# A change to a kernel

A Trainium2 kernel in raw Bass. Each change is traced through the code before it is run; then its result is given, and at the end why.

## The inputs

From the reference program:

~~~python
kernel_name = 'mk_sandwich_d2_jaxref_r8_966fe1'
~~~

The reference program's inputs, by name, type and shape:

~~~text
L0_attn_hidden_states: float32 [2, 512, 512]
L0_attn_W_in: float32 [2048, 512]
L0_attn_conv_w: float32 [1024, 4]
L0_attn_conv_b: float32 [1024]
L0_attn_W_x: float32 [64, 1024]
L0_attn_W_dt: float32 [1024, 32]
L0_attn_b_dt: float32 [1024]
L0_attn_A_log: float32 [1024, 16]
L0_attn_D: float32 [1024]
L0_attn_W_out: float32 [512, 1024]
L0_ffn_gate_qweight: int32 [64, 1376]
L0_ffn_gate_scales: float16 [4, 1376]
L0_ffn_gate_zeros: int32 [4, 172]
L0_ffn_up_qweight: int32 [64, 1376]
L0_ffn_up_scales: float16 [4, 1376]
L0_ffn_up_zeros: int32 [4, 172]
L0_ffn_down_qweight: int32 [172, 512]
L0_ffn_down_scales: float16 [11, 512]
L0_ffn_down_zeros: int32 [11, 64]
L1_attn_Wq: float32 [512, 16, 32]
L1_attn_bq: float32 [16, 32]
L1_attn_Wk: float32 [512, 16, 1]
L1_attn_bk: float32 [16, 1]
L1_attn_Wv: float32 [512, 16, 1]
L1_attn_bv: float32 [16, 1]
L1_ffn_gate_w: float32 [512, 8]
L1_ffn_up_w: float32 [512, 1024]
L1_ffn_down_w: float32 [1024, 512]
L1_ffn_fc1_w: float32 [512, 256]
L1_ffn_fc2_w: float32 [256, 512]
L1_ffn_expert_w: float32 [256, 256]
L1_ffn_ln_gamma: float32 [512]
L1_ffn_ln_beta: float32 [512]
~~~

## The kernel

This version passes the check below. Parts that the changes do not touch are left out, as marked.

~~~python
import numpy as np
import concourse.bass as bass
from concourse import mybir
from contextlib import ExitStack
F32 = mybir.dt.float32
F16 = mybir.dt.float16
F32R = mybir.dt.float32r
I32 = mybir.dt.int32
ALU = mybir.AluOpType
ACT = mybir.ActivationFunctionType
AX = mybir.AxisListType
P = 128
NB = 2
L = 512
NT = L // P
H = 512
KH = H // P
DIN = 1024
DC = DIN // P
NS = 16
R = 32
KCONV = 4
# ... lines 23 to 34 left out
GN = NS // SG
QP = GN * KH // 2
NCH = NB * DC
NPAIR = NCH * QP
SZ = 2 * KH * P + H
SLOTS = 4
BIG = 1e30
TINY = 1e-20
EPS = 1e-5
EPS16 = float(np.float16(1e-5))
EPS_RMS = 1e-6
# ... lines 46 to 54 stand in the diff
def dve_c(i):
# ... lines 56 to 70 stand in the diff
        (11, 3): [("wr", 0)], (12, 1): [("wr", 1)], (12, 2): [("wr", 2)], (12, 3): [("wr", 3)],
        (13, 0): [("tr", "ffn", 0, 0)], (13, 1): [("tr", "ffn", 0, 1)], (13, 3): [("tr", "ffn", 0, 2)],
        (14, 0): [("tr", "ffn", 0, 3)],
        (14, 1): [("part", 0)], (14, 2): [("part", 1)], (14, 3): [("part", 2)], (15, 1): [("part", 3)]}
# ... lines 75 to 86 stand in the diff
    for cc in range(NCH):
        for s in range(GN):
            if item in side_work(cc, s):
                return cc * QP + 2 * s
    return None
# ... lines 92 to 98 stand in the diff
    items += [("out", 1, t) for t in range(NT)]
    for i in range(IC):
        items += [("g", 0, i), ("u", 0, i)]
        if i >= TURN_FIRST:
            items += [("tr", "ffn", 1, i - TURN_FIRST)]
    for i in range(IC):
        items += [("g", 1, i), ("u", 1, i)]
        if i == 4:
            items += [("tr", "att", 0, t) for t in range(NT)]
        if i == 5:
            items += [("qkv", 0)]
        if i == 9:
            items += [("tr", "moe", 0, t) for t in range(NT)]
    for b in range(NB):
        items += [("lt", b), ("routed", b, 0), ("logits", b)]
        items += [("routed", b, t) for t in range(1, NT)]
        for i in range(MI):
            items += [("up", b, i)]
            if b == 0 and i == 1:
                items += [("tr", "att", 1, t) for t in range(NT)]
            if b == 0 and i == 2:
                items += [("qkv", 1)]
            if b == 0 and i == MI - 1:
                items += [("tr", "moe", 1, t) for t in range(NT)]
    return {item: n for n, item in enumerate(items)}
def ln_order():
    groups = [("ssm", 1), ("out", 0), ("ffn", 0), ("out", 1), ("ffn", 1)]
# ... lines 126 to 132 left out
    groups += [("ssm", 0)]
    return {g: n for n, g in enumerate(groups)}
def build(nc, x_in, ident_in, meanmat_in, shift_in, shifts_in, w_in, conv_in, par_in, alog_in, wx_in, wdt_in,
# ... lines 136 to 138 left out
    LN = ln_order()
    NG = len(LN)
    XN = {}
    for item in WORK:
        if item[0] == "tr":
            XN[item[1:]] = len(XN)
    bc_dram = nc.dram_tensor("bc_scratch", [NB, 2 * NS, L], F32).ap()
    rep_dram = nc.dram_tensor("rep_scratch", [2, NCH, P, L], F32).ap()
    c_dram = nc.dram_tensor("c_scratch", [IC, 2, SZ], F16).ap()
    wr_dram = nc.dram_tensor("wr_scratch", [H, H], F32).ap()
    with ExitStack() as ctx:
# ... lines 150 to 162 left out
        mv = at("mv", 17, [NG, NT, 2])
        std = at("std", 18, [NG, NT])
        rstd = at("rstd", 18.5, [NG, NT])
# ... lines 166 to 173 left out
        snmr = at("snmr", 26.96875, [NT])
        asum = at("asum", 19, [NT])
        avar = at("avar", 19.03125, [NT])
        nmean = at("nmean", 19.0625, [NT])
# ... lines 178 to 181 left out
        wx = at("wx", 20, [DC, 64])
# ... lines 183 to 194 left out
        u1 = at("u1", 139, [DC, L])
# ... lines 196 to 212 left out
        ssm = at("ssm", 199, [L])
# ... lines 214 to 309 left out
        rep_stored = sem("rep_stored")
# ... lines 311 to 320 left out
        work_ready = sem("work_ready")
# ... lines 322 to 324 left out
        std_ready = sem("std_ready")
# ... lines 326 to 330 left out
        u_ready = sem("u_ready")
# ... lines 332 to 360 left out
        gate_done = sem("gate_done")
        out_done = sem("out_done")
        nmr_ready = sem("nmr_ready")
        snmr_ready = sem("snmr_ready")
# ... lines 365 to 400 left out
        def bank(item):
            return psum[:, RING + ring(item)[0], :]
        def taken_sem(item):
            return taken[ring(item)[0]]
        def wait_work(eng, item):
            eng.wait_ge(work_ready, WORK[item] + 1)
        def wait_taken(eng, item):
            eng.wait_ge(taken_sem(item), ring(item)[1] + 1)
# ... lines 409 to 414 left out
        def _(sp_):
            def load(dst, src, s):
                sp_.dma_start(dst, src).then_inc(s, 16)
            def spread(src, k):
# ... lines 419 to 424 left out
            def load_wx(h):
                part = slice(h * DIN // 4, (h + 1) * DIN // 4)
# ... lines 427 to 450 left out
            def store_bc(b):
                sp_.wait_ge(ssmn_ready, b + 1)
                sp_.dma_start(bc_dram[b], ssmn[R:R + 2 * NS, :]).then_inc(bc_stored, 16)
# ... lines 454 to 461 left out
            def load_b(b, n):
                if b:
                    sp_.wait_ge(bmul_done, (DC - 1) * QP + 2 * n + 1)
                load(bc[:, n, :], bc_dram[b:b + 1, SG * n:SG * (n + 1), :].broadcast_to([P // SG, SG, L]), ld_b[b][n])
            def load_c(b, n):
                if b:
                    wait_c(sp_, (DC - 1) * QP + 2 * n + 1)
                a = NS + SG * n
                load(bc[:, GN + n, :], bc_dram[b:b + 1, a:a + SG, :].broadcast_to([P // SG, SG, L]), ld_c[b][n])
            def store_rep(cc):
                sp_.wait_ge(dut_ready, 2 * cc - 1)
                sp_.dma_start(rep_dram[1, cc], (du1 if cc == 1 else du_t)[:]).then_inc(rep_stored, 16)
                sp_.wait_ge(dut_ready, 2 * cc)
                sp_.dma_start(rep_dram[0, cc], (dt1_log if cc == 1 else dt_t)[:]).then_inc(rep_stored, 16)
                sp_.wait_ge(rep_stored, 32 * cc)
            def load_rep(cc):
                if cc >= 2:
                    sp_.wait_ge(exp_done, (cc - 1) * QP)
                for k in range(KH):
                    load(rep_dt[:, cc % 2, k, :], spread(rep_dram[0, cc], k), ld_rdt[cc % 2])
                if cc >= 2:
                    sp_.wait_ge(bmul_done, (cc - 1) * QP - 1)
# ... lines 484 to 516 left out
            wait_taken(sp_, ("gate", 1, DC - 1))
# ... lines 518 to 535 left out
            sp_.wait_ge(y_taken, NCH)
# ... lines 537 to 551 left out
            load(moe_w["gate"][0][:], gate_in.rearrange("p (c k) -> p c k", c=KH), ld_att)
# ... lines 553 to 570 left out
        def _(pe):
# ... lines 572 to 575 left out
            def turn(layer, b, t, src):
                item = ("tr", layer, b, t)
# ... lines 578 to 582 left out
                last.then_inc(work_ready, 1)
            def product(item, parts, rows=P, cols=slice(0, L)):
                for n, (lhsT, rhs) in enumerate(parts):
                    last = pe.matmul(bank(item)[0:rows, cols], lhsT, rhs, start=(n == 0), stop=(n == len(parts) - 1))
                return last
            def halves(w_hi, w_lo, v_hi, v_lo):
                return [(w_hi, v_hi), (w_lo, v_hi), (w_hi, v_lo)]
            def x_part(b, c):
# ... lines 591 to 599 left out
                product(item, parts).then_inc(work_ready, 1)
            def ssm_first(c):
                pe.wait_ge(u_ready, c + 1)
                last = pe.matmul(psum[0:2 * R, 0, :], wx[:, c, :], u0[:, c, :], start=(c == 0), stop=(c == DC - 1))
                if c == DC - 1:
# ... lines 605 to 613 stand in the diff
                    pe.matmul(psum[0:2 * R, 1, :], meanmat[0:2 * R, :], sq[0:2 * R, :], start=True, stop=True)\
                        .then_inc(ms_ready, 1)
                else:
                    item = ("ms", 1)
                    start(item)
                    product(item, [(meanmat[0:2 * R, :], sq[0:2 * R, :])], rows=2 * R).then_inc(work_ready, 1)
            def dt_part(cc):
# ... lines 621 to 624 left out
                product(item, [(wdt[0:2 * R + 1, c * P:(c + 1) * P], ssmn[0:2 * R + 1, :])]).then_inc(work_ready, 1)
            def gate_part(b, c):
                item = ("gate", b, c)
                start(item)
                product(item, [(w_g[:, k, c * P:(c + 1) * P], xT[:, k, :]) for k in range(KH)])\
                    .then_inc(work_ready, 1)
            def turn_fc1(k):
# ... lines 632 to 636 left out
                last.then_inc(work_ready, 1)
            def w1_part(m):
# ... lines 639 to 642 left out
                product(item, [(expw[:, k, m * P:(m + 1) * P], fc1t[:, k, :]) for k in range(LAT)])\
                    .then_inc(work_ready, 1)
            def wr_part(h):
# ... lines 646 to 649 left out
                product(item, [(w1t[:, m, h * P:(h + 1) * P], fc2w[:, m, :]) for m in range(LAT)])\
                    .then_inc(work_ready, 1)
# ... lines 652 to 659 left out
            def out_partial(t):
                item = ("part", t)
                pe.wait_ge(y_taken, DC + parts_of(t))
                start(item)
                product(item, [(u0[:, c, t * P:(t + 1) * P], wout[:, c, :]) for c in range(parts_of(t))])\
                    .then_inc(work_ready, 1)
            def out_part(b, t):
                item = ("out", b, t)
                start(item)
                product(item, [(gated[b][:, c, t * P:(t + 1) * P], wout[:, c, :])
                               for c in range(parts_of(t) * b, DC)])\
                    .then_inc(work_ready, 1)
            def qkv_part(b):
                pe.wait_ge(ld_att, 16 * 7)
                pe.wait_ge(wq_done, 2)
                for t in range(NT):
                    wait_taken(pe, ("tr", "att", b, t))
                start(("qkv", b))
                for t in range(NT):
                    last = product(("qkv", b), [(xTa[b][:, k, t * P:(t + 1) * P], wqkv[:, k, :]) for k in range(KH)],
                                   cols=slice(t * QKV, (t + 1) * QKV))
                last.then_inc(work_ready, 1)
# ... lines 682 to 686 left out
            for t in range(NT):
                turn("ssm", 0, t, xn)
                keep_clock(2 if t < NT - 1 else 6)
            for t in range(NT):
                wait_taken(pe, ("tr", "ssm", 0, t))
            def spread_one(src, k, out):
                rows = slice(k * P // KH, (k + 1) * P // KH)
                return pe.matmul(out, sel[rows].rearrange("p d j -> p (d j)"), src[rows, :], start=True, stop=True)
# ... lines 695 to 698 left out
            def spread_du(k):
                item = ("spread", k)
                start(item)
                spread_one(du_t, k, bank(item)).then_inc(work_ready, 1)
            def gate_half(b, c, h):
                item = ("gate", b, c)
# ... lines 705 to 709 left out
                if h == 1:
                    last.then_inc(work_ready, 1)
# ... lines 712 to 728 left out
            gate_half(0, 0, 1)
            pe.wait_ge(sel_ready, 1)
            wait_taken(pe, ("dt", 0))
            spread_dt_half(0)
            pe.wait_ge(du0_ready, 1)
            spread_one(du_t, 0, psum[:, Y_BANK, :])
# ... lines 735 to 742 stand in the diff
                b, c = divmod(cc, DC)
                for s in range(GN):
                    for item in side_work(cc, s):
                        if item[0] == "dt":
                            dt_part(item[1])
                        if item[0] == "tr":
                            turn(*item[1:], xn)
                        if item[0] == "part":
# ... lines 751 to 757 left out
                        if item[0] == "x":
                            if item[2] == 0:
                                for t in range(NT):
                                    wait_taken(pe, ("tr", "ssm", 1, t))
                            x_part(*item[1:])
                        if item[0] == "cv":
                            conv_part(item[2])
                        if item[0] == "ssm":
                            ssm_second()
                        if item[0] == "ms":
                            ms_part(1)
                        if item[0] == "gate":
                            gate_part(*item[1:])
                        if item[0] == "out":
                            pe.wait_ge(ld_wout, 16)
                            pe.wait_ge(y_taken, DC)
                            out_part(*item[1:])
# ... lines 775 to 780 stand in the diff
                                             start=True, stop=False)
                        last.then_inc(diag_used, 1)
                    i = cc * QP + 2 * s
                    if cc == 0 and s == 0:
                        pe.wait_ge(stk_ready, 1)
                    wait_c(pe, i + 1)
# ... lines 787 to 790 left out
            pe.wait_ge(y_taken, NCH)
            for t in range(NT):
                out_part(1, t)
            for b in range(NB):
                for t in range(NT):
                    wait_taken(pe, ("tr", "ffn", b, t))
                def down(i):
# ... lines 798 to 804 left out
                    for t in range(NT):
                        cols = slice(t * P, (t + 1) * P)
# ... lines 807 to 811 left out
                for i in range(IC):
# ... lines 813 to 815 left out
                    for j, name in enumerate("gu"):
# ... lines 817 to 819 left out
                        for kk in range(KH):
                            w = slice((2 * kk + j) * P, (2 * kk + j + 1) * P)
                            parts += halves(gu_hi[:, i, w], gu_lo[:, i, w], xf_hi[b][:, kk, :],
                                            xf_lo[b][:, kk, :])
                        product(item, parts).then_inc(work_ready, 1)
# ... lines 825 to 843 left out
            for b in range(NB):
                for t in range(NT):
                    wait_taken(pe, ("tr", "moe", b, t))
# ... lines 847 to 851 left out
                product(("lt", b), parts, rows=NE).then_inc(work_ready, 1)
                mw_ready(1, KH)
                for t in range(NT):
# ... lines 855 to 861 left out
                    product(item, parts).then_inc(work_ready, 1)
                    if t == 0:
# ... lines 864 to 868 left out
                        last.then_inc(work_ready, 1)
# ... lines 870 to 898 left out
                for i in range(MI):
# ... lines 900 to 904 left out
                    product(item, parts).then_inc(work_ready, 1)
# ... lines 906 to 925 left out
        def _(dve):
            n_chain = [0]
            def link(ins):
                n_chain[0] += 1
                ins.then_inc(dve_chain, 1)
                dve.wait_ge(dve_chain, n_chain[0])
            def stats(group, tiles):
# ... lines 933 to 935 left out
                link(last)
                for j in range(len(tiles)):
                    last = dve.bn_aggr(mv[:, n, j, :], bst[:, j, :])
                last.then_inc(stats_ready, 1)
                dve.wait_ge(stats_ready, n + 1)
            def inv_std(group, tiles):
                n = LN[group]
                dve.wait_ge(std_ready, n + 1)
            def mean_of(group, j):
                return mv[:, LN[group], j, 0:1]
            def rstd_of(group, j):
                return rstd[:, LN[group], j:j + 1]
            def x_tiles(b):
                return [x[:, b * NT + t, :] for t in range(NT)]
            def norm_tile(layer, b, t, dst):
                n = XN[(layer, b, t)]
                if n >= 2:
                    back = [k for k, v in XN.items() if v == n - 2][0]
                    wait_work(dve, ("tr",) + back)
                dve.tensor_scalar(dst[:, n % 2, :], x[:, b * NT + t, :], mean_of((layer, b), t),
                                  rstd_of((layer, b), t), ALU.subtract, ALU.mult).then_inc(xn_ready, 1)
            def conv(b, c):
# ... lines 958 to 960 left out
                for j in range(1, KCONV):
                    last = dve.scalar_tensor_tensor(a[:, j:], src[:, 0:L - j],
                                                    convw[:, c, KCONV - 1 - j:KCONV - j], a[:, j:],
                                                    ALU.mult, ALU.add)
                    if j < KCONV - 1:
                        link(last)
# ... lines 967 to 970 left out
            def scan(i):
                two = slice(2 * (i % 2), 2 * (i % 2) + 2)
# ... lines 973 to 981 left out
                dve.tensor_tensor_scan(h, a, dbu[:, i % DBS].rearrange("p e t -> p (e t)"), 0.0, ALU.mult, ALU.add)\
                    .then_inc(scan_done, 1)
            def times_c(i):
                n = i % QP // 2
                two = slice(2 * (i % 2), 2 * (i % 2) + 2)
                dve.wait_ge(scan_done, i + 1)
                if i % (DC * QP) < QP:
                    dve.wait_ge(ld_c[i // (DC * QP)][n], 16)
                free_hc(i)
                dve.tensor_tensor(hc[:, i % HCS], psum[:, two, :],
                                  bc[:, GN + n, :].unsqueeze(1).broadcast_to([P, 2, L]), ALU.mult)\
                    .then_inc(cmul_done, 1)
            def dt_sum(cc):
                item = ("dt", cc)
                dve.wait_ge(sp_ready, cc + 1)
                dve.scalar_tensor_tensor(dt_t[:], bank(item), 0.0, dt_t[:], ALU.max, ALU.add)\
                    .then_inc(taken_sem(item), 1)
# ... lines 999 to 1005 stand in the diff
                dve.wait_ge(rr_ready, b + 1)
                root = bank(("ms", 1)) if b else psum[:, 1, :]
                dve.tensor_tensor(ssmn[0:64, :], ssm[0:64, :], root[0:64, :], ALU.mult).then_inc(ssmn_ready, 1)
                if b:
                    dve.wait_ge(ssmn_ready, 2)
                    dve.nop().then_inc(taken_sem(("ms", 1)), 1)
# ... lines 1012 to 1016 left out
            def scaled(i):
# ... lines 1018 to 1021 left out
                dve.tensor_tensor(w32[i % SLOTS][:], z, sc, ALU.mult).then_inc(w32_done, 1)
# ... lines 1023 to 1028 left out
            def low_turned(b, tiles=range(NT)):
                for t in tiles:
                    item = ("tr", "ffn", b, t)
                    cols = slice(t * P, (t + 1) * P)
# ... lines 1033 to 1035 left out
            def low_moe(b):
                for t in range(NT):
                    item = ("tr", "moe", b, t)
                    cols = slice(t * P, (t + 1) * P)
# ... lines 1040 to 1044 left out
            def first_of(t):
                dve.wait_ge(ld_xt[t], 16)
                link(dve.bn_stats(bst[:, t, :], x[:, t, :]))
                dve.bn_aggr(mv[:, LN[("ssm", 0)], t, :], bst[:, t, :]).then_inc(first_stats, 1)
            def first_norm(t):
                dve.wait_ge(first_stats, t + 1)
                dve.wait_ge(first_std, t + 1)
                norm_tile("ssm", 0, t, xn)
# ... lines 1053 to 1060 left out
            for t in range(NT):
                item = ("tr", "ssm", 0, t)
                cols = slice(t * P, (t + 1) * P)
# ... lines 1064 to 1067 left out
            dve.memset(wdt[R:2 * R, :], 0.0).then_inc(bias_ready, 1)
            dve.wait_ge(ld_ident, 16)
            link(dve.tensor_reduce(sel1[:], ident[:].rearrange("p (k d) -> p d k", k=KH), AX.X, ALU.add))
            dve.tensor_copy(sel[:], sel1[:].unsqueeze(2).broadcast_to([P, P // SG, SG])).then_inc(sel_ready, 1)
            dve.tensor_reduce(mask[:], ident[:].rearrange("p (d j) -> p j d", j=SG), AX.X, ALU.add)
            link(dve.tensor_reduce(stk[:], ident[:].rearrange("p (d j) -> p d j", j=SG), AX.X, ALU.add))
            def zero_points(words, rows, width, raw, done):
                n = width // 8
                link(dve.tensor_tensor(raw[0:rows, :].rearrange("p (a b) -> p a b", b=8),
                                       words[0:rows, :].unsqueeze(2).broadcast_to([rows, n, 8]),
                                       shifts[0:rows, :].unsqueeze(1).broadcast_to([rows, n, 8]),
                                       ALU.logical_shift_right))
                link(dve.tensor_scalar(raw[0:rows, :], raw[0:rows, :], 15, None, ALU.bitwise_and))
                dve.tensor_scalar(done[0:rows, :], raw[0:rows, :], 1.0, None, ALU.add).then_inc(z_done, 1)
            def own_decay():
                flat = am4[:].rearrange("p k c n -> p (k c n)").rearrange("p (m j) -> p m j", j=SG)
                link(dve.tensor_tensor(flat,
                                       al4[:].rearrange("p k c n -> p (k c n)").rearrange("p (m j) -> p m j", j=SG),
                                       mask[:].unsqueeze(1).broadcast_to([P, KH * DC * GN, SG]), ALU.mult))
# ... lines 1087 to 1098 left out
            link(dve.tensor_copy(ssm[0:64, :], psum[0:64, 0, :]))
# ... lines 1100 to 1102 left out
            dve.tensor_scalar(aneg[:], aneg[:], -1.0, -TINY, ALU.mult, ALU.min).then_inc(a_ready, 1)
            dve.wait_ge(ld_x1, 16)
            stats(("ssm", 1), x_tiles(1))
            dt_sum(0)
            wait_taken(dve, ("dt", 0))
            dve.tensor_tensor(du_t[:], dt_t[:], u0[:, 0, :], ALU.mult).then_inc(du0_ready, 1)
            dve.wait_ge(spread_done, 1)
            dve.tensor_copy(rep_dt[:, 0, 1, 1:], psum[:, 1, 1:]).then_inc(spread_dt[0], 1)
            wait_work(dve, ("spread", 1))
            dve.wait_ge(ld_b[0][0], 16)
            dve.tensor_tensor(dbu[:, 0], psum[:, Y_BANK:Y_BANK + 2, :],
                              bc[:, 0, :].unsqueeze(1).broadcast_to([P, 2, L]), ALU.mult).then_inc(first_dbu, 1)
            dve.wait_ge(z_stored, 64)
            for i in range(NPAIR):
                cc, q = divmod(i, QP)
                scan(i)
                if not on_pool(i):
# ... lines 1120 to 1132 stand in the diff
                    if i == pair_of(("tr", "ffn", 0, t)) + 3:
                        low_turned(0, [t])
            unpack(0)
            unpack(1)
            take_y(NCH - 1)
            def ffn_times(b, i):
# ... lines 1139 to 1143 left out
                dve.tensor_tensor(it[:, k % 2, :], sg[:, k % 2, :], bank(("u", b, i)), ALU.mult)\
# ... lines 1145 to 1153 left out
            def ffn_stats16(b):
                dve.wait_ge(y16_done, NT * (b + 1))
                n = LN[("ffn16", b)]
                for t in range(NT):
                    last = dve.bn_stats(bst[:, t, :], y16[:, t, :])
                link(last)
                for t in range(NT):
                    last = dve.bn_aggr(mv[:, n, t, :], bst[:, t, :])
                link(last)
                link(dve.tensor_copy(m16[:, b, :, :], mv[:, n, :, :]))
                dve.tensor_scalar(ve16[:, b, :, 0], m16[:, b, :, 1], EPS16, None, ALU.add).then_inc(stats_ready, 1)
            def ffn_inv16(b):
                n = LN[("ffn16", b)]
                dve.wait_ge(std_ready, n + 1)
                link(dve.reciprocal(rstd[:, n, :], ve16[:, b, :, 1]))
            def ffn_add16(b, t):
                n = LN[("ffn16", b)]
                link(dve.tensor_scalar(d16[:], y16[:, t, :], m16[:, b, t, 0:1], None, ALU.subtract))
                link(dve.tensor_scalar(n16[:], d16[:], rstd[:, n, t:t + 1], None, ALU.mult))
                link(dve.tensor_tensor(x[:, b * NT + t, :], x[:, b * NT + t, :], n16[:], ALU.add))
            full = [P, NT, DH, DH]
            def att_scores(b):
# ... lines 1176 to 1183 left out
                link(dve.tensor_tensor(sc[:], q_b, k_b, ALU.mult))
                link(dve.tensor_reduce(smax[:], sc[:], AX.X, ALU.max))
                dve.tensor_tensor(sc[:], sc[:], smax[:].unsqueeze(3).broadcast_to(full), ALU.subtract)\
                    .then_inc(s_ready, 1)
            def att_values(b):
# ... lines 1189 to 1191 left out
                link(dve.tensor_tensor(sc[:], pr[:], v_b, ALU.mult))
                dve.tensor_reduce(num[:], sc[:], AX.X, ALU.add)
                link(dve.reciprocal(den[:], den[:]))
                link(dve.tensor_tensor(num[:], num[:], den[:], ALU.mult))
                stats(("atto", b), [num[:, t, :] for t in range(NT)])
            def att_add(b):
                group = ("atto", b)
# ... lines 1199 to 1233 left out
            def add_partial(t):
                item = ("out", 1, t)
                wait_work(dve, item)
                wait_taken(dve, ("part", t))
# ... lines 1238 to 1326 left out
            def moe_affine(b, tiles=range(NT)):
                for t in tiles:
                    y = rt[b][:, t, :]
                    group = ("moei", b, t)
# ... lines 1331 to 1334 left out
            def moe_norm(b, tiles=range(NT)):
                for t in tiles:
                    y = rt[b][:, t, :]
                    group = ("moeo", b, t)
# ... lines 1339 to 1345 left out
            for i in range(MI):
# ... lines 1347 to 1352 left out
                if i == 6:
                    inv_std(("moe", 1), NT)
# ... lines 1355 to 1383 left out
        def _(act):
            n_chain = [0]
            def link(ins):
                n_chain[0] += 1
                ins.then_inc(act_chain, 1)
                act.wait_ge(act_chain, n_chain[0])
            def root(group, tiles):
                n = LN[group]
                act.wait_ge(stats_ready, n + 1)
                link(act.activation(std[:, n, 0:tiles], mv[:, n, 0:tiles, 1], ACT.Ln, bias=epst[:, 0:1]))
                act.activation(rstd[:, n, 0:tiles], std[:, n, 0:tiles], ACT.Exp, scale=-0.5)\
                    .then_inc(std_ready, 1)
            def root16(b):
                act.wait_ge(stats_ready, LN[("ffn16", b)] + 1)
                act.activation(ve16[:, b, :, 1], ve16[:, b, :, 0], ACT.Sqrt).then_inc(std_ready, 1)
            def take_turned(layer, b, t, dst):
                item = ("tr", layer, b, t)
                wait_work(act, item)
                act.copy(dst[:, :, t * P:(t + 1) * P], bank(item).rearrange("p (k t) -> p k t", k=KH))\
                    .then_inc(taken_sem(item), 1)
            def keep_gate(b, c):
# ... lines 1405 to 1413 stand in the diff
                part = slice(4 * h, 4 * h + 4)
                for c in range(4 * h, 4 * h + 4):
                    wait_taken(act, ("x", 1, c))
                act.activation(u1[:, part, :], u1[:, part, :], ACT.Silu).then_inc(u_ready, 1)
            def conv_tap(b, c):
                item = ("x", b, c)
                wait_work(act, item)
                act.activation(u[b][:, c, :], bank(item), ACT.Identity, bias=par[:, 0, c:c + 1],
                               scale=convw[:, c, KCONV - 1:KCONV]).then_inc(conv_ready, 1)
# ... lines 1423 to 1426 left out
            def conv_diagonals(c):
# ... lines 1428 to 1430 left out
                for k in range(KCONV):
                    last = act.activation(cdiag[c % 2][:, k, :], ident[:], ACT.Identity, scale=convw[:, c, k:k + 1])
                last.then_inc(cdiag_ready, 1)
            def take_conv(c):
                item = ("x", 1, c)
                act.wait_ge(cv_ready, c + 1)
                act.activation(u1[:, c, :], bank(item), ACT.Identity, bias=par[:, 0, c:c + 1])\
                    .then_inc(taken_sem(item), 1)
            def conv_silu(c):
                wait_taken(act, ("x", 0, c))
                act.activation(u0[:, c, :], u0[:, c, :], ACT.Silu).then_inc(u_ready, 1)
            def square(b):
# ... lines 1443 to 1445 left out
                else:
                    item = ("ssm", 1)
                    wait_work(act, item)
                    act.copy(ssm[0:64, :], bank(item)[0:64, :]).then_inc(sq_taken, 1)
# ... lines 1450 to 1453 left out
            def inv_rms(b):
                if b:
                    wait_work(act, ("ms", 1))
                    mean = bank(("ms", 1))[0:64, :]
# ... lines 1458 to 1460 left out
                link(act.activation(rr[0:64, :], mean, ACT.Ln, bias=epst[0:64, 1:2]))
                act.activation(mean, rr[0:64, :], ACT.Exp, scale=-0.5).then_inc(rr_ready, 1)
            def sp_abs(cc):
                item = ("dt", cc)
                wait_work(act, item)
                if cc > 1:
                    act.wait_ge(rep_stored, 32 * (cc - 1))
                link(act.activation(dt_t[:], bank(item), ACT.Abs))
            def sp_exp(cc):
                link(act.activation(dt_t[:], dt_t[:], ACT.Exp, scale=-1.0))
            def sp_log(cc):
                act.activation(dt_t[:], dt_t[:], ACT.Ln, bias=1.0).then_inc(sp_ready, 1)
            def d_matrix(cc):
                if cc:
                    act.wait_ge(diag_used, cc)
                act.activation(diag[:], ident[:], ACT.Identity, scale=par[:, 2, cc % DC:cc % DC + 1])\
# ... lines 1477 to 1483 left out
            def decay(i):
                cc, q = divmod(i, QP)
# ... lines 1486 to 1493 left out
                for e in range(2):
                    k = 2 * (q % 2) + e
                    last = act.activation(psum[:, 2 * (i % 2) + e, :], rep_dt[:, cc % 2, k, :], ACT.Exp,
                                          scale=aneg[:, k, c, n:n + 1])
                last.then_inc(exp_done, 1)
            def take_out(t):
                item = ("out", 0, t)
                wait_work(act, item)
                act.activation(obuf[0][:, t, :], bank(item), ACT.Identity, accum_out=asum[:, t:t + 1])\
                    .then_inc(taken_sem(item), 1)
            def take_partial(t):
# ... lines 1505 to 1512 stand in the diff
                act.activation(xn[:, n % 2, :], x[:, NT + t, :], ACT.Identity, bias=snmr[:, t:t + 1],
                               scale=rstd[:, LN[("ssm", 1)], t:t + 1]).then_inc(xn_ready, 1)
            def sums(t):
                act.wait_ge(out_done, t + 1)
                link(act.activation(spare[:], x[:, t, :], ACT.Identity, accum_out=asum[:, t:t + 1]))
            def less_mean():
                link(act.activation(nmean[:], asum[:], ACT.Copy, scale=-1.0 / H))
            def squares(group, t, tile):
                ins = act.activation(spare[:], tile, ACT.Square, bias=nmean[:, t:t + 1], accum_out=avar[:, t:t + 1])
                if t < NT - 1:
                    link(ins)
                else:
                    ins.then_inc(stats_ready, 1)
            def own_root(group, dst, done):
                n = LN[group]
                act.wait_ge(stats_ready, n + 1)
                link(act.activation(std[:, n, 0:NT], avar[:], ACT.Ln, bias=epst[:, 0:1], scale=1.0 / H))
                act.activation(rstd[:, n, 0:NT], std[:, n, 0:NT], ACT.Exp, scale=-0.5).then_inc(std_ready, 1)
                act.wait_ge(std_ready, n + 1)
                for t in range(NT):
                    ins = act.activation(dst[:, t:t + 1], nmean[:, t:t + 1], ACT.Copy, scale=rstd[:, n, t:t + 1])
                ins.then_inc(done, 1)
            def norm_ffn(t):
                n = XN[("ffn", 0, t)]
                back = [k for k, v in XN.items() if v == n - 2][0]
                wait_work(act, ("tr",) + back)
                act.wait_ge(fnmr_ready, 1)
                act.activation(xn[:, n % 2, :], x[:, t, :], ACT.Identity, bias=fnmr[:, t:t + 1],
                               scale=rstd[:, LN[("ffn", 0)], t:t + 1]).then_inc(xn_ready, 1)
            def norm_out(b, t):
                act.wait_ge(nmr_ready, b + 1)
                act.activation(obuf[b][:, t, :], obuf[b][:, t, :], ACT.Identity, bias=(nmr1 if b else nmr)[:, t:t + 1],
                               scale=rstd[:, LN[("out", b)], t:t + 1]).then_inc(on_ready, 1)
            def norm_ffn_last(t):
                act.wait_ge(fnmr_ready, 2)
                act.activation(obuf[1][:, t, :], x[:, NT + t, :], ACT.Identity, bias=fnmr1[:, t:t + 1],
                               scale=rstd[:, LN[("ffn", 1)], t:t + 1]).then_inc(xn_ready, 1)
            def high_turned(b, tiles=range(NT)):
                for t in tiles:
                    item = ("tr", "ffn", b, t)
# ... lines 1553 to 1557 left out
            def high_x(t):
                item = ("tr", "ssm", 0, t)
# ... lines 1560 to 1565 left out
            def first_root(t):
                n = LN[("ssm", 0)]
                act.wait_ge(first_stats, t + 1)
                link(act.activation(std[:, n, t:t + 1], mv[:, n, t, 1:2], ACT.Ln, bias=epst[:, 0:1]))
                act.activation(rstd[:, n, t:t + 1], std[:, n, t:t + 1], ACT.Exp, scale=-0.5).then_inc(first_std, 1)
# ... lines 1571 to 1597 left out
            sp_abs(0)
            sp_exp(0)
            sp_log(0)
            wait_work(act, ("dt", 1))
            link(act.activation(dt1_log[:], bank(("dt", 1)), ACT.Abs))
            act.activation(dt1_pos[:], bank(("dt", 1)), ACT.Relu).then_inc(taken_sem(("dt", 1)), 1)
            keep_gate(0, 0)
            link(act.activation(dt1_log[:], dt1_log[:], ACT.Exp, scale=-1.0))
# ... lines 1606 to 1609 left out
            def spread_du_copy(k):
                item = ("spread", k)
# ... lines 1612 to 1632 left out
            spread_dt_copy(3)
            decay(1)
            act.wait_ge(first_dbu, 1)
            act.copy(rep_du[:, 0, 0, :], psum[:, Y_BANK, :])
            spread_du_copy(1)
            for i in range(NPAIR):
# ... lines 1639 to 1664 stand in the diff
                    if i == pair_of(("tr", "ffn", 0, t)) + 3:
                        high_turned(0, [t])
                    if i == pair_of(("part", t)) + 4:
                        take_partial(t)
                for k in range(LAT):
                    if i == pair_of(("ft", k)) + 3:
                        take_fc1t(k)
                    if i == pair_of(("w1", k)) + 3:
                        take_w1(k)
                for h in range(KH):
                    if i == pair_of(("wr", h)) + 3:
                        take_wr(h)
                for c in range(DC):
                    if i == pair_of(("cv", 1, c)) + 4:
                        take_conv(c)
                    if i == pair_of(("x", 1, c)) + (3 if c else 4):
                        conv_diagonals(c)
# ... lines 1682 to 1704 stand in the diff
                if i == last + 4:
                    wait_taken(act, ("out", 0, NT - 1))
                    less_mean()
                    squares(("out", 0), 0, obuf[0][:, 0, :])
                    squares(("out", 0), 1, obuf[0][:, 1, :])
                if i == last + 5:
# ... lines 1711 to 1721 left out
                if i in (pair_of(("out", 0, NT - 1)) + 8, pair_of(("out", 0, NT - 1)) + 9):
                    first = 2 * (i - pair_of(("out", 0, NT - 1)) - 8)
                    for t in range(first, first + 2):
# ... lines 1725 to 1737 left out
            def high_moe(b):
                for t in range(NT):
                    item = ("tr", "moe", b, t)
# ... lines 1741 to 1764 left out
            def att_exp(b):
                act.wait_ge(s_ready, b + 1)
                act.activation(pr[:], sc[:], ACT.Exp, scale=float(DH) ** -0.5).then_inc(p_ready, 1)
            act.wait_ge(exp_done, NPAIR)
# ... lines 1769 to 1774 left out
            for k in range(NB * IC):
# ... lines 1776 to 1799 left out
                if k in (TURN_FIRST - 1, TURN_FIRST):
                    first = 2 * (k - TURN_FIRST + 1)
                    for t in range(first, first + 2):
                        norm_ffn_last(t)
                if k == IC:
                    act.wait_ge(ld_att, 16 * 7)
                    act.copy(moe_w["gate"][1][:], moe_w["gate"][0][:]).then_inc(mw_hi[0], 1)
# ... lines 1807 to 1882 left out
        def _(pool):
            def dt_times_u(cc):
                b, c = divmod(cc, DC)
                wait_taken(pool, ("dt", cc))
                pool.wait_ge(rep_stored, 32 * (cc - 1))
                pool.tensor_tensor(du_t[:], dt_t[:], u[b][:, c, :], ALU.mult).then_inc(dut_ready, 1)
                pool.wait_ge(dut_ready, 2 * cc - 1)
                pool.memset(dt_t[:, 0:1], BIG).then_inc(dut_ready, 1)
            def times_b(i):
                cc, q = divmod(i, QP)
# ... lines 1893 to 1895 left out
                if i == 1:
                    pool.wait_ge(ld_b[0][0], 16)
                    wait_taken(pool, ("spread", 2))
                    wait_taken(pool, ("spread", 3))
                if i == 2:
                    wait_taken(pool, ("spread", 1))
# ... lines 1902 to 1905 left out
                pool.tensor_tensor(dbu[:, i % DBS], rep_du[:, cc % 2, k:k + 2, :],
                                   bc[:, n, :].unsqueeze(1).broadcast_to([P, 2, L]), ALU.mult).then_inc(bmul_done, 1)
            def times_c(i):
                n = i % QP // 2
                pool.wait_ge(scan_done, i + 1)
                if i % (DC * QP) < QP:
                    pool.wait_ge(ld_c[i // (DC * QP)][n], 16)
                pool.tensor_tensor(hc[:, i % HCS], hc[:, i % HCS],
                                   bc[:, GN + n, :].unsqueeze(1).broadcast_to([P, 2, L]), ALU.mult)\
# ... lines 1915 to 1919 left out
            for t in range(NT):
                wait_taken(pool, ("tr", "ssm", 0, t))
# ... lines 1922 to 1928 left out
            pool.tensor_tensor(du1[:], dt1_log[:], u0[:, 1, :], ALU.mult).then_inc(dut_ready, 1)
            pool.wait_ge(dut_ready, 1)
            pool.memset(dt1_log[:, 0:1], BIG).then_inc(dut_ready, 1)
            for i in range(1, DBS):
                times_b(i)
            for i in range(NPAIR):
                cc, q = divmod(i, QP)
                if on_pool(i):
# ... lines 1937 to 1944 stand in the diff
                    pool.tensor_tensor(x[:, t, :], x[:, t, :], obuf[0][:, t, :], ALU.add).then_inc(out_done, 1)
            for t in range(NT):
                pool.wait_ge(on_ready, NT + t + 1)
                pool.tensor_tensor(x[:, NT + t, :], x[:, NT + t, :], obuf[1][:, t, :], ALU.add).then_inc(out_done, 1)
            def low_moe_weights(n, names):
# ... lines 1950 to 1958 left out
            low_moe_weights(0, ["gate"])
# ... lines 1960 to 1970 left out
            for b in range(NB):
                for i in range(MI):
# ... lines 1973 to 1976 left out
                    pool.tensor_tensor(h2[:, k % 2, :], h1[:, k % 2, :], h1[:, k % 2, :], ALU.mult)\
# ... lines 1978 to 1983 left out
def kernel(**inputs):
# ... lines 1985 to 1993 left out
    def pad(a, rows, width):
        out = np.zeros((rows, width), a.dtype)
# ... lines 1996 to 1998 left out
    for a, e in ((0, R), (R, R + NS), (R + NS, R + 2 * NS)):
# ... lines 2000 to 2050 left out
~~~

## The check

Each version is built for the chip and then run in the instruction-level simulator with its race detector on. The run must end, and the outputs must be finite and agree with the reference within bounds. A version can fail by a data race, a semaphore race, a deadlock, NaN or inf, wrong values, a read of memory that it has not written, or a refusal by the build. The simulator fills memory that was never written with NaN and refuses most reads of bytes that still belong to an earlier tile.

## Change 1, to the kernel above

~~~diff
--- before.py
+++ after.py
@@ -46,9 +46,10 @@
 LOG_EXP = "natural_log_exp_and_others"
 SILU = "silu_and_others"
 POOL_C = ((1, 4, 6), (2, 5))
-POOL_MORE = (0, 1)
-POOL_LESS = (DC + 2,)
-SILU_AT = (QP, 2 * QP + 3, 5 * QP + 1, 7 * QP + 7, 8 * QP + 7)
+POOL_MORE = (1,)
+POOL_LESS = (0, DC + 2)
+SILU_AT = (QP, 4 * QP + 3, 5 * QP + 4, 7 * QP + 7, 8 * QP + 7)
+GATES_LATE = DC - 1
 def on_pool(i):
     c, q = divmod(i, QP)
     return q in POOL_C[0 if c in POOL_MORE else 1 if c in POOL_LESS else c % 2]
@@ -56,15 +57,16 @@
     return sum(not on_pool(j) for j in range(i + 1))
 def pool_c(i):
     return sum(on_pool(j) for j in range(i + 1))
-SIDE = {(0, 1): [("gate", 0, 3)], (0, 2): [("gate", 0, 4)], (0, 3): [("gate", 0, 5)],
-        (1, 0): [("gate", 0, 6)], (1, 1): [("gate", 0, 7)], (1, 2): [("tr", "ssm", 1, 0), ("tr", "ssm", 1, 1)],
-        (1, 3): [("tr", "ssm", 1, 2), ("tr", "ssm", 1, 3)], (2, 0): [("x", 1, 0)],
-        (2, 1): [("x", 1, 1), ("cv", 1, 0)], (2, 2): [("cv", 1, 1)], (2, 3): [("x", 1, 2)],
-        (3, 0): [("x", 1, 3), ("cv", 1, 2)], (3, 1): [("x", 1, 4), ("cv", 1, 3)], (3, 2): [("cv", 1, 4)],
-        (3, 3): [("x", 1, 5)], (4, 0): [("x", 1, 6), ("cv", 1, 5)], (4, 1): [("x", 1, 7), ("cv", 1, 6)],
-        (4, 2): [("cv", 1, 7)], (5, 0): [("gate", 1, 0)], (5, 1): [("ssm", 1)], (5, 2): [("gate", 1, 1)],
-        (5, 3): [("ms", 1)],
-        (6, 2): [("gate", 1, 2)], (6, 3): [("gate", 1, 3)], (7, 1): [("gate", 1, 4)], (7, 2): [("gate", 1, 5)],
+SIDE = {(0, 1): [("gate", 0, 1), ("gate", 0, 2)], (0, 2): [("gate", 0, 3), ("dt", 2)], (0, 3): [("gate", 0, 4)],
+        (1, 0): [("gate", 0, 5), ("tr", "ssm", 1, 0), ("tr", "ssm", 1, 1)],
+        (1, 1): [("tr", "ssm", 1, 2), ("tr", "ssm", 1, 3), ("dt", 3)], (1, 2): [("gate", 0, 6)], (1, 3): [("x", 1, 0)],
+        (2, 0): [("cv", 1, 0)], (2, 1): [("x", 1, 1)], (2, 2): [("x", 1, 2), ("cv", 1, 1)], (2, 3): [("cv", 1, 2)],
+        (3, 0): [("x", 1, 3)], (3, 1): [("cv", 1, 3)], (3, 2): [("x", 1, 4)], (3, 3): [("x", 1, 5), ("cv", 1, 4)],
+        (4, 0): [("cv", 1, 5)], (4, 1): [("x", 1, 6)], (4, 2): [("x", 1, 7), ("cv", 1, 6)],
+        (4, 3): [("dt", 7), ("cv", 1, 7)],
+        (5, 0): [("gate", 1, 0)], (5, 1): [("gate", 1, 1)], (5, 2): [("ssm", 1)], (5, 3): [("gate", 0, 7)],
+        (6, 0): [("ms", 1)], (6, 1): [("gate", 1, 2)], (6, 2): [("dt", 8)], (6, 3): [("gate", 1, 3)],
+        (7, 1): [("gate", 1, 4)], (7, 2): [("gate", 1, 5)],
         (7, 3): [("gate", 1, 6)], (8, 0): [("gate", 1, 7)], (8, 1): [("out", 0, 0)], (8, 3): [("out", 0, 1)],
         (9, 1): [("out", 0, 2)], (9, 3): [("out", 0, 3)],
         (10, 1): [("ft", 0)], (10, 2): [("ft", 1)], (11, 1): [("w1", 0)], (11, 2): [("w1", 1)],
@@ -75,12 +77,14 @@
 def parts_of(t):
     return DC - 1 if t == NT - 1 else DC - 2
 TURN_FIRST = IC - NT
-GATES_FIRST = 3
 SSM_EARLY = 3
-DT_LATE = {0: 2, DC - 2: 1}
+OWN_PLACE = [item for items in SIDE.values() for item in items if item[0] == "dt"]
+ABS_AT = {3: 4}
+LOG_AT = {2: 4}
+SUM_AT = {2: 4, 3: 4, 7: 4, 8: 4}
 def side_work(cc, s):
     items = []
-    if cc + 2 < NCH and s == DT_LATE.get(cc, 0):
+    if cc + 2 < NCH and s == 0 and ("dt", cc + 2) not in OWN_PLACE:
         items += [("dt", cc + 2)]
     return items + SIDE.get((cc, s), [])
 def pair_of(item):
@@ -92,7 +96,6 @@
 def pe_order():
     items = [("tr", "ssm", 0, t) for t in range(NT)] + [("x", 0, c) for c in range(DC)]
     items += [("dt", 0), ("dt", 1), ("gate", 0, 0)] + [("spread", k) for k in range(1, KH)]
-    items += [("gate", 0, c) for c in range(1, GATES_FIRST)]
     for cc in range(NCH):
         for s in range(GN):
             items += [item for item in side_work(cc, s) if item[0] != "cv"]
@@ -605,9 +608,13 @@
                     last.then_inc(ssm_ready, 1)
             def ssm_second():
                 item = ("ssm", 1)
-                pe.wait_ge(u_ready, DC + 2)
                 start(item)
-                product(item, [(wx[:, c, :], u1[:, c, :]) for c in range(DC)], rows=2 * R).then_inc(work_ready, 1)
+                for c in range(DC):
+                    if c % 4 == 0:
+                        pe.wait_ge(u_ready, DC + 1 + c // 4)
+                    last = pe.matmul(bank(item)[0:2 * R, :], wx[:, c, :], u1[:, c, :], start=(c == 0),
+                                     stop=(c == DC - 1))
+                last.then_inc(work_ready, 1)
             def ms_part(b):
                 pe.wait_ge(sq_ready, b + 1)
                 if b == 0:
@@ -735,8 +742,6 @@
             for k in range(1, KH):
                 spread_du(k)
             spread_dt_half(1)
-            for c in range(1, GATES_FIRST):
-                gate_part(0, c)
             def y_rows(k):
                 return psum[k * P // KH:(k + 1) * P // KH, Y_BANK, :]
             for cc in range(NCH):
@@ -775,6 +780,8 @@
                     if s == 0:
                         if cc:
                             pe.wait_ge(y_taken, cc)
+                        else:
+                            wait_taken(pe, ("spread", 1))
                         pe.wait_ge(diag_ready, cc + 1)
                         for k in range(KH):
                             last = pe.matmul(y_rows(k), diag[:, k * P // KH:(k + 1) * P // KH], u[b][:, c, :],
@@ -999,7 +1006,10 @@
             def take_y(cc):
                 b, c = divmod(cc, DC)
                 dve.wait_ge(nsum_done, GN * (cc + 1))
-                dve.wait_ge(gate_done, b * 2 + c // 4 + 1)
+                if b:
+                    dve.wait_ge(gate_done, 4 + c // 4)
+                else:
+                    dve.wait_ge(gate_done, 3 if c >= GATES_LATE else 1 + c // 4)
                 dve.tensor_tensor(gated[b][:, c, :], gated[b][:, c, :], psum[:, Y_BANK, :], ALU.mult)\
                     .then_inc(y_taken, 1)
             def normed_ssm(b):
@@ -1120,13 +1130,9 @@
                     times_c(i)
                 if cc and q == 1:
                     take_y(cc - 1)
-                if i == QP + 1:
-                    inv_std(("ssm", 1), NT)
-                    n = LN[("ssm", 1)]
-                    dve.scalar_tensor_tensor(snmr[:], mv[:, n, :, 0], -1.0, rstd[:, n, :], ALU.mult, ALU.mult)\
-                        .then_inc(snmr_ready, 1)
-                if cc + 2 < NCH and q == 5 + DT_LATE.get(cc, 0):
-                    dt_sum(cc + 2)
+                for k in range(2, NCH):
+                    if i == pair_of(("dt", k)) + SUM_AT.get(k, 5):
+                        dt_sum(k)
                 if i == pair_of(("ms", 1)) + 2:
                     normed_ssm(1)
                 for t in range(NT):
@@ -1405,9 +1411,9 @@
                 item = ("gate", b, c)
                 wait_work(act, item)
                 act.copy(gated[b][:, c, :], bank(item)).then_inc(taken_sem(item), 1)
-            def silu_gates(b, h):
-                part = slice(4 * h, 4 * h + 4)
-                for c in range(4 * h, 4 * h + 4):
+            def silu_gates(b, first, end):
+                part = slice(first, end)
+                for c in range(first, end):
                     wait_taken(act, ("gate", b, c))
                 act.activation(gated[b][:, part, :], gated[b][:, part, :], ACT.Silu).then_inc(gate_done, 1)
             def silu_u(h):
@@ -1505,8 +1511,16 @@
                 item = ("part", t)
                 wait_work(act, item)
                 act.copy(obuf[1][:, t, :], bank(item)).then_inc(taken_sem(item), 1)
+            def own_shift(group):
+                n = LN[group]
+                act.wait_ge(std_ready, n + 1)
+                link(act.activation(nmean[:], mv[:, n, :, 0], ACT.Copy, scale=-1.0))
+                for t in range(NT):
+                    ins = act.activation(snmr[:, t:t + 1], nmean[:, t:t + 1], ACT.Copy, scale=rstd[:, n, t:t + 1])
+                ins.then_inc(snmr_ready, 1)
             def norm_ssm(t):
                 n = XN[("ssm", 1, t)]
+                act.wait_ge(rep_stored, 32)
                 back = [k for k, v in XN.items() if v == n - 2][0]
                 wait_work(act, ("tr",) + back)
                 act.wait_ge(snmr_ready, 1)
@@ -1639,26 +1653,25 @@
                 cc, q = divmod(i, QP)
                 if i >= 2:
                     decay(i)
-                if 3 <= i < 2 + GATES_FIRST:
-                    keep_gate(0, i - 2)
-                if i == 6:
+                if i == 3:
                     root(("ssm", 1), NT)
+                if i == 4:
+                    own_shift(("ssm", 1))
                 if q == 4 and cc + 1 < NCH:
                     d_matrix(cc + 1)
-                if cc + 2 < NCH:
-                    late = DT_LATE.get(cc, 0)
-                    if q == 3 + late:
-                        sp_abs(cc + 2)
-                    if q == 4 + late:
-                        sp_exp(cc + 2)
-                    if q == 5 + late:
-                        sp_log(cc + 2)
+                for k in range(2, NCH):
+                    if i == pair_of(("dt", k)) + ABS_AT.get(k, 3):
+                        sp_abs(k)
+                    if i == pair_of(("dt", k)) + 4:
+                        sp_exp(k)
+                    if i == pair_of(("dt", k)) + LOG_AT.get(k, 5):
+                        sp_log(k)
                 for t in range(NT):
-                    if i == pair_of(("tr", "ssm", 1, t)) + 3:
+                    if i == pair_of(("tr", "ssm", 1, t)) + 4:
                         take_turned("ssm", 1, t, xT)
                     if i == pair_of(("out", 0, t)) + 4:
                         take_out(t)
-                    if i == pair_of(("tr", "ssm", 1, 0)) + (3 if t >= 2 else -2):
+                    if i == pair_of(("tr", "ssm", 1, 0)) + (4 if t >= 2 else -2):
                         norm_ssm(t)
                     if i == pair_of(("tr", "ffn", 0, t)) - 1:
                         norm_ffn(t)
@@ -1682,23 +1695,24 @@
                         take_x(c)
                     if i == pair_of(("gate", 1, c)) + 4:
                         keep_gate(1, c)
-                    if c >= GATES_FIRST and i == pair_of(("gate", 0, c)) + 3:
+                    if c and i == pair_of(("gate", 0, c)) + (4 if c == 2 else 3):
                         keep_gate(0, c)
                 if i == pair_of(("ssm", 1)) + 4:
                     square(1)
                 if i == pair_of(("ms", 1)) + 3:
                     inv_rms(1)
                 if i == SILU_AT[0]:
-                    silu_gates(0, 0)
+                    silu_gates(0, 0, 4)
                 if i == SILU_AT[1]:
-                    silu_gates(0, 1)
+                    silu_gates(0, 4, GATES_LATE)
+                    silu_u(0)
                 if i == SILU_AT[2]:
-                    silu_u(0)
                     silu_u(1)
                 if i == SILU_AT[3]:
-                    silu_gates(1, 0)
+                    silu_gates(0, GATES_LATE, DC)
+                    silu_gates(1, 0, 4)
                 if i == SILU_AT[4]:
-                    silu_gates(1, 1)
+                    silu_gates(1, 4, DC)
                 if i in SILU_AT:
                     act.preload_act_table_set(LOG_EXP)
                 last = pair_of(("out", 0, NT - 1))
@@ -1937,8 +1951,9 @@
                     times_c(i)
                 if i + DBS < NPAIR:
                     times_b(i + DBS)
-                if i - 6 - DT_LATE.get((i - 6) // QP, 0) in range(0, NPAIR - 2 * QP, QP):
-                    dt_times_u((i - 6) // QP + 2)
+                for k in range(2, NCH):
+                    if i == pair_of(("dt", k)) + SUM_AT.get(k, 5) + 1:
+                        dt_times_u(k)
                 t = i - pair_of(("out", 0, NT - 1)) - 9
                 if 0 <= t < NT:
                     pool.wait_ge(on_ready, t + 1)
~~~

### Trace

1. Diff in order.
- POOL_MORE and POOL_LESS: on_pool for chunk 0 changes from (1,4,6) to (2,5). SILU_AT moves three entries. GATES_LATE=7 is new.
- SIDE: gates, turns, x, cv, ssm, ms and three dt items move over PE, and so over ring banks.
- OWN_PLACE, ABS_AT, LOG_AT, SUM_AT replace DT_LATE. side_work and pe_order follow.
- ssm_second: per-half u_ready waits. PE loses its early gates and waits for ("spread", 1) before Y_BANK.
- take_y: new gate_done thresholds. DVE snmr is removed, and ACT own_shift writes nmean and snmr. norm_ssm waits rep_stored 32.
- ACT, DVE and Pool triggers for dt, gates, turns and silu move.

2. Sizes. KH=4, DC=8, and SIDE uses s=0..3, so GN=4, QP=8, NPAIR=128. SILU_AT is (8, 35, 44, 63, 71). The slot formula is left out. The printed `psum[:, Y_BANK:Y_BANK + 2, :]` pairs Y_BANK with the bank of ("spread", 1), while decay owns banks 0 to 3; a ring of three banks (5, 6, 7) fits, since ("spread", 1) is item 15 and 15 mod 3 = 0.

3. New PE order after item 17 (spread 3): gate01=18, gate02=19, gate03=20, dt2=21, gate04=22, gate05=23, tr0=24, tr1=25, tr2=26, tr3=27, dt3=28, gate06=29, x0=30, dt4=31, x1=32, x2=33. Later come dt7=41, gate10=42, gate11=43, ssm=44, gate07=45, ms=46, gate12=47, dt8=48.

4. Can the first trips block? gate01 needs spread 1 taken and gate02 needs spread 2; ACT does `spread_du_copy(1)` before its loop. Gates 1 to 3 are taken at ACT trips 5, 6, 7. Silu at 8 waits for gates 0 to 3, and take_y(0) runs at DVE trip 9. The new else branch, `wait_taken(pe, ("spread", 1))`, is met by the same pre-loop copy. These waits resolve.

5. dt chain. dt2 sits at pair 4: abs 7, exp and log 8, DVE sum 8, Pool product 9. dt3 sits at pair 10: abs and exp 14, log 15, DVE sum 14. Does DVE at 14 wait on an ACT step that needs DVE? ACT trip 15 needs bank use from trip 13, which DVE has passed. sp_abs(3) waits `rep_stored` 64, fed by Pool trip 9. dt7 at pair 38: abs 41, log 43, sum 42, Pool 43. dt8 at 52: abs 55, log 57, sum 56, Pool 57, before decay(64); dt9's abs is at 59. No cycle shows. The SP order around store_bc(1) is left out.

6. Silu counts. gate_done increments are (0,0:4) at 8, (0,4:7) at 35, (0,7:8) then (1,0:4) at 63, and (1,4:8) at 71. take_y for b=0 waits 1, 2 and, for c=7, 3. For b=1 it waits 4 and 5. Gate07 is produced at pair 46 and taken at 49; gate13 at 54 and 58; gate17 at 64 and 68. Each take precedes its silu, and take_y(7) runs at trip 65. The thresholds agree.

7. ssm_second waits u_ready 9 and 10. silu_u(0) at 35 follows take_conv(3) at 30. silu_u(1) at 44 follows take_conv(7) at 42. PE at pair 44 holds until ACT trip 44, and decay(44) needs only pair 42. normed_ssm(1) at DVE 50 waits for inv_rms at ACT 51, which needs pair 49. dt7's read of ssmn precedes ms on PE. Closed.

8. Statistics. root at trip 3, then own_shift at 4: `act.wait_ge(std_ready, n + 1)`, a linked nmean, then snmr; norm_ssm at 6 waits snmr_ready. All operands are ACT-legal SBUF slices. The removed DVE block leaves no printed reader of snmr other than ACT.

9. Now the moved gates against their moving operand. `gate_part` reads `xT[:, k, :]` for either b. `take_turned("ssm", 1, t, xT)` writes `dst[:, :, t * P:(t + 1) * P]` into that same xT. Does every batch 0 gate finish first? Formerly gate07 at (1,1) preceded the turns at (1,2) on PE, and ACT's `wait_work(act, item)` for a turn implied all batch 0 gates had finished, since the Trainium skill's TensorE page has matmuls complete in program order. Now gates 1 to 5 (items 18 to 23) still precede tr0=24, but gate06 is item 29 and gate07 is item 45.

10. Trace gate06 at PE pair 12. Its ring slot waits for item 26, tr2. ACT takes tr0 and tr1 at trip 12, and tr2 then tr3 at trip 14. Once tr2 is taken, PE may start four matmuls reading all 512 columns of xT, while ACT copies tr3 into columns 384 to 511. Does anything order these? ACT's tr3 copy waits for item 27 only. PE's printed waits before gate06 include slot 29 on 26, slot 28 on 25, and wait_c values up to pair 11. None includes tr3's taken increment. The `("x", 1, 0)` branch, which waits for all four turns, comes at (1,3), after gate06. The read and the write are unordered, and they fall right next to each other in time. This is a race on SBUF.

11. Step 10 rests on the inferred three-bank ring. Under another ring size, would the order be good? Only a slot wait that covers tr3 would remove the race, and then gate06 would read batch 1 data anyway. Gate06 cannot precede the batch 1 copies, because a wait on tr2 follows tr0 and tr1.

12. Gate07 at (5,3) runs after the x branch has waited for all turns, so xT wholly holds batch 1. `gated[0][:, 7, :]` receives the batch 1 gate; take_y(7) multiplies it into batch 0's output. That is ordered but wrong, and finite.

13. Weighing. Waits, counts and legality resolve on the printed lines. Two faults share one cause: xT has a single copy. The unordered xT access at gate06 comes at about trip 14, well before any output is compared, and the race detector is on. Wrong values in gate06 and gate07 would follow if the race went unreported. The forecast is a data race between the tr3 copy into xT on ACT and the gate06 matmul reads on PE, with wrong values as second choice.

Verdict before the run: it fails with a data race (chance of passing: 4 in 100).

### Result

The version failed with a data race.

~~~text
RaceCondition: Single-core race (core 0)
READ(xT_95) without proper synchronization with prior op WRITE(xT_95) which is Activation instruction #114, but this READ is only synchronized with Activation instructions through #113.
Prior Instruction I-5302 : ACT TensorCopy wait:S[work_ready]>=28 out=[dt.float32@xT_95_set+384:[[2048, 128], [512, 4], [1, 128]]] in=[dt.float32@psum_set+2560:[[4096, 128], [1, 512]]]  update:S[taken_0]++1
Current Instruction I-915 :  PE Matmult wait:S[taken_2]>=9 out=[dt.float32@psum_set+3584:[[4096, 128], [1, 512]]] in=[dt.float32@xT_95_set:[[2048, 128], [1, 512]], dt.float32@w_g_80_set+768:[[4096, 128], [1, 128]]] start_tensor_calc=True stop_tensor_calc=False tile_size=(128, 128) tile_position=(0, 0) 
~~~

## Trying a fix

Steps 9, 10 and 12 found it. I-5302 is tr3's copy into xT columns 384 onward (work_ready 28); I-915 is gate06 (weights at 768, taken_2 at 9). Both gate06 and gate07 must precede the turns: a wait alone would give them batch 1 data.

~~~diff
--- before.py
+++ after.py
@@ -59,11 +59,12 @@
     return sum(on_pool(j) for j in range(i + 1))
 SIDE = {(0, 1): [("gate", 0, 1), ("gate", 0, 2)], (0, 2): [("gate", 0, 3), ("dt", 2)], (0, 3): [("gate", 0, 4)],
-        (1, 0): [("gate", 0, 5), ("tr", "ssm", 1, 0), ("tr", "ssm", 1, 1)],
-        (1, 1): [("tr", "ssm", 1, 2), ("tr", "ssm", 1, 3), ("dt", 3)], (1, 2): [("gate", 0, 6)], (1, 3): [("x", 1, 0)],
+        (1, 0): [("gate", 0, 5), ("gate", 0, 6)],
+        (1, 1): [("gate", 0, 7), ("tr", "ssm", 1, 0), ("tr", "ssm", 1, 1)],
+        (1, 2): [("tr", "ssm", 1, 2), ("tr", "ssm", 1, 3), ("dt", 3)], (1, 3): [("x", 1, 0)],
         (2, 0): [("cv", 1, 0)], (2, 1): [("x", 1, 1)], (2, 2): [("x", 1, 2), ("cv", 1, 1)], (2, 3): [("cv", 1, 2)],
         (3, 0): [("x", 1, 3)], (3, 1): [("cv", 1, 3)], (3, 2): [("x", 1, 4)], (3, 3): [("x", 1, 5), ("cv", 1, 4)],
         (4, 0): [("cv", 1, 5)], (4, 1): [("x", 1, 6)], (4, 2): [("x", 1, 7), ("cv", 1, 6)],
         (4, 3): [("dt", 7), ("cv", 1, 7)],
-        (5, 0): [("gate", 1, 0)], (5, 1): [("gate", 1, 1)], (5, 2): [("ssm", 1)], (5, 3): [("gate", 0, 7)],
+        (5, 0): [("gate", 1, 0)], (5, 1): [("gate", 1, 1)], (5, 2): [("ssm", 1)],
         (6, 0): [("ms", 1)], (6, 1): [("gate", 1, 2)], (6, 2): [("dt", 8)], (6, 3): [("gate", 1, 3)],
         (7, 1): [("gate", 1, 4)], (7, 2): [("gate", 1, 5)],
~~~

All batch 0 gates become items up to 25, before tr0 at 26, so work_ready orders every xT copy after them. Turns are taken at ACT trips 14 and 16; x0 at pair 14 waits for trip 16. dt3 moves to pair 12: abs 16, log 17, sum 16, Pool 17, the same margin as dt8. Gate_done counts stay. The main risks are left-out buffer depths, the SP order, and a second fault of the change that the race hid. Chance of passing: 77 in 100.

The patched version passed the check.

The run bears out the forecast. The patched version was not run on a chip. The patch cures the fault: gates 6 and 7 read batch 0 from `xT` by issue order, with no wait added. It gives up gate 7's late place at (5, 3) and puts turns and dt3 later. The cause's "must precede the turns" is too strong: the gates must read before the copies that overwrite `xT`, and a second buffer for `xT`, if there is room, would also serve. No part of the patch was tested alone.

## Why change 1 failed

Matmuls complete in program order (the Trainium skill's TensorE page), so a turn's `wait_work` before its copy into `xT` covers every gate issued ahead of that turn, and no gate issued behind it. A slot wait covers the copy that last used that slot and the ACT copies before it, and none after it: the message has gate 6 synchronized with ACT only up to the instruction before tr3's copy.

Before the change that order protected `xT`: gate 7 stood at (1, 1) and the turns began at (1, 2).

A chip would be harmed (not run): by the code, columns 0 to 383 already hold batch 1 when gate 6 reads, whichever way the race over the last 128 goes.

The trace in hindsight. The forecast of a data race was right, and step 10 decided it. One step is false: step 1 says "SILU_AT moves three entries"; the values go from (8, 19, 41, 63, 71) to (8, 35, 44, 63, 71), so two move. Nothing rested on it. Steps 2, 4, 10 and 11 rest on a three-bank ring, inferred because the slot formula is left out; the message's banks 5 and 7, with `taken_0` and `taken_2`, agree with it. The second fault, gate 7 computed from batch 1 in step 12, follows from the code but was not reached by the failing run. The patched version does not have it, since gate 7 is now item 25 and the first turn item 26.

To carry over. When matmuls are moved past the transposes that refill a shared operand such as `xT`, check that every reader of the old contents is still ordered before the copies that overwrite it, by issue order ahead of the transposes or by a wait of the copies on the readers. Do not count on the reader's own ring-slot wait: it does not cover refill copies later than the one that used that slot, and even a wait for every copy would hand the reader the new contents.
